# A change to a kernel

A Trainium2 kernel in raw Bass for eight cores. Each change is traced through the code before it is run; then its result is given, and at the end why.

## The inputs

From the reference program:

~~~python
kernel_name = 'mk_seq_postln_d1_jaxref_1024_c9778b'
def setup_inputs(seed: int = 0):
    np.random.seed(seed)
    _w = jnp.asarray
    def _L0_attn_setup():
        import jax, jax.numpy as jnp
        import numpy as np
        HEADS = 16
        DIM_HEAD = 64
        WINDOW = 128
        LOOK_BACKWARD = 1
        LOOK_FORWARD = 0
        THETA = 10000.0
        PAD_VALUE = -1
        def look_around(x, backward, forward, pad_value, axis):
            w = x.shape[axis]
            size = backward + forward + 1
            pads = [(0, 0)] * x.ndim
            pads[axis] = (backward, forward)
            p = jnp.pad(x, pads, constant_values=pad_value)
            segs = [jax.lax.slice_in_dim(p, s, s + w, axis=axis) for s in range(size)]
            return jnp.concatenate(segs, axis=axis + 1)
        def rotate_half(t):
            t1, t2 = jnp.split(t, 2, axis=-1)
            return jnp.concatenate([-t2, t1], axis=-1)
        key = jax.random.key(seed)
        k1, k2, k3 = jax.random.split(key, 3)
        dim = 1024
        x = jax.random.normal(k1, (4, 4096, dim), dtype=jnp.float32)
        W_qkv = jax.random.normal(k2, (dim, 3 * HEADS * DIM_HEAD), dtype=jnp.float32) * dim ** (-0.5)
        W_out = jax.random.normal(k3, (HEADS * DIM_HEAD, dim), dtype=jnp.float32) * (HEADS * DIM_HEAD) ** (-0.5)
        return {'x': x, 'W_qkv': W_qkv, 'W_out': W_out}
    _L0_attn_in = _L0_attn_setup()
    def _L0_ffn_setup():
        import jax, jax.numpy as jnp
        import numpy as np
        DIM = 1024
        HIDDEN = 3072
        SCALE = 1.0 / 127.0
        def _dequant(w_int, dtype):
            return w_int.astype(dtype) * jnp.asarray(SCALE, dtype)
        key = jax.random.key(seed)
        k_x, k_g, k_u, k_d = jax.random.split(key, 4)
        x = jax.random.normal(k_x, (4, 2048, DIM), dtype=jnp.float32)
        w_gate = jax.random.randint(k_g, (HIDDEN, DIM), -127, 128, dtype=jnp.int32)
        w_up = jax.random.randint(k_u, (HIDDEN, DIM), -127, 128, dtype=jnp.int32)
        w_down = jax.random.randint(k_d, (DIM, HIDDEN), -127, 128, dtype=jnp.int32)
        return {'x': x, 'w_gate': w_gate, 'w_up': w_up, 'w_down': w_down}
    _L0_ffn_in = _L0_ffn_setup()
    _d = {
        "L0_attn_x": _L0_attn_in["x"],
        "L0_attn_W_qkv": _L0_attn_in["W_qkv"],
        "L0_attn_W_out": _L0_attn_in["W_out"],
        "L0_ffn_w_gate": _L0_ffn_in["w_gate"],
        "L0_ffn_w_up": _L0_ffn_in["w_up"],
        "L0_ffn_w_down": _L0_ffn_in["w_down"],
    }
    _x0 = _d["L0_attn_x"]
    _d["L0_attn_x"] = jax.random.normal(jax.random.fold_in(jax.random.key(seed), 1), (16, 2048, 1024), dtype=_x0.dtype)
    del _x0
    return _d
~~~

## The kernel

This version passes the check below. Parts that the changes do not touch are left out, as marked.

~~~python
import numpy as np
import ml_dtypes
import concourse.bass as bass
import concourse.mybir as mybir
from concourse.bass_utils import run_bass_kernel_spmd
from contextlib import ExitStack
F32 = mybir.dt.float32
F16 = mybir.dt.float16
BF16 = mybir.dt.bfloat16
I32 = mybir.dt.int32
AF = mybir.ActivationFunctionType
ALU = mybir.AluOpType
NCORES = 8
B, S, D = 16, 2048, 1024
H, DH, WS = 16, 64, 128
HID = 3072
SEQ_PER_CORE = B // NCORES
TOK = SEQ_PER_CORE * S
TILE = 512
NT = TOK // TILE
TPS = NT // SEQ_PER_CORE
WPT = TILE // WS
DC = D // 128
HC = HID // 128
NPAIR = 8
NQKV = 24
LEAD = 7
ORDER = [0, 1, 2, 16, 17, 18, 19] + list(range(3, 16)) + [20, 21, 22, 23]
PLACE = {g: k for k, g in enumerate(ORDER)}
SLOT = {(22 * k) // 16: ORDER[LEAD + k] for k in range(NQKV - LEAD)}
SLOT_1 = {hc: 12 + hc for hc in range(4)}
SLOT_1.update({8 + 2 * k: 16 + k for k in range(8)})
AMONG_0 = {0: [(0, 10), (0, 11)], 1: [(0, 12), (0, 13)], 2: [(0, 14), (0, 15)],
           4: [(1, 0)], 5: [(1, 1)], 6: [(1, 2)], 7: [(1, 3)]}
FREE_1 = [2, 2, 7, 8, 9, 10, 13, 14]
THETA = 10000.0
ESHIFT = 5.0
EPS = 1e-5
QKV_BANK = [0, 1, 2, 3] + [(4, 6, 7, 5)[i % 4] for i in range(20)]
QKV_BANK_1 = [6, 7, 6, 7, 0, 4, 0, 4, 0, 4, 6, 7, 5, 4] + [(6, 7, 5, 4)[i % 4] for i in range(10)]
QK_BANK_0 = [4, 5, 6, 7, 4, 5, 6, 7] + [6, 7] * 4
V_BANKS_0 = [4, 5, 6, 7, 0, 1, 2, 3]
D_BANK = [6, 7, 6, 7, 6, 7, 6, 7]
QUARTER_BANK = [7, 0]
O_BANK = [[7, 6], [7, 6], [7, 6], [6, 7]]
def bank_of(t, i):
    if t == 0:
        return QK_BANK_0[i]
    return QKV_BANK_1[i] if t == 1 else QKV_BANK[PLACE[i]]
def gu_bank(t, hc):
    if t == NT - 1 and 2 <= hc < 4:
        return 6 if hc == 2 else 4
    return 2 * (hc % 2)
def slot_of(t):
    return SLOT if t else SLOT_1
def unit_of(t, u):
    if t == 0:
        return 2 * (u // 2 % 2) + u % 2, u // 4
    return u // 4, u % 4
def _host_tables():
    inv_freq = 1.0 / THETA ** (np.arange(0, DH, 2, dtype=np.float64) / DH)
    d_in_head = np.arange(128) % 64
    freq_p = inv_freq[d_in_head % 32]
    ang = np.arange(S, dtype=np.float64)[None, :] * freq_p[:, None]
    sign = np.where(d_in_head < 32, -1.0, 1.0)[:, None]
    cs = np.stack([np.cos(ang).reshape(128, TPS, TILE), (np.sin(ang) * sign).reshape(128, TPS, TILE)], axis=2)
    j = np.arange(128)[:, None]
    i = np.arange(128)[None, :]
    tabs = {
        "cs": np.ascontiguousarray(cs.transpose(1, 0, 2, 3).reshape(TPS, 128, 2 * TILE)).astype(np.float16),
        "mask": np.concatenate([(j >= i), (j <= i)], axis=1).astype(np.float16) * np.float16(65504.0),
        "id16": np.eye(128).astype(np.float16),
        "idbf": np.eye(128).astype(ml_dtypes.bfloat16),
    }
    consts = np.zeros((128, 8), dtype=np.float32)
    consts[:, 0] = -ESHIFT
    consts[:, 1] = 1.0 / 127.0
    consts[:, 2] = 1.0 / (127.0 * 127.0)
    consts[:, 3] = EPS
    consts[:, 4] = -0.5
    consts[:, 5] = DH ** (-0.5)
    tabs["consts"] = consts
    return tabs
def build_core_program():
    nc = bass.Bass("TRN2", target_bir_lowering=False)
    x_fm = nc.dram_tensor("x_fm", [SEQ_PER_CORE, D, S], F32, kind="ExternalInput").ap()
    x_tm = nc.dram_tensor("x_tm", [SEQ_PER_CORE, S, D], F32, kind="ExternalInput").ap()
    wqk_d = nc.dram_tensor("wqk_d", [16, 128, 1024], F32, kind="ExternalInput").ap()
    wv_d = nc.dram_tensor("wv_d", [8, 128, 1024], F32, kind="ExternalInput").ap()
    wo_d = nc.dram_tensor("wo_d", [8, 128, 1024], F32, kind="ExternalInput").ap()
    wgu_d = nc.dram_tensor("wgu_d", [HC, 128, 2048], I32, kind="ExternalInput").ap()
    wd_d = nc.dram_tensor("wd_d", [HC, 128, 1024], I32, kind="ExternalInput").ap()
    out_tm = nc.dram_tensor("out_tm", [SEQ_PER_CORE, S, D], F32, kind="ExternalOutput").ap()
    cst = {k: nc.inline_tensor(v, "c_" + k).ap() for k, v in _host_tables().items()}
    with ExitStack() as top:
        sb = lambda name, shape, dt: top.enter_context(nc.sbuf_tensor(name, shape, dt))
        consts = sb("consts", [128, 8], F32)
        mask = sb("mask", [128, 256], F16)
        id16 = sb("id16", [128, 128], F16)
        idbf = sb("idbf", [128, 128], BF16)
        cs = sb("cs", [128, 2 * TILE], F16)
        wv = sb("wv", [128, 8 * 1024], F16)
        wo = sb("wo", [128, 8 * 1024], F16)
        wd = sb("wd", [128, HC * 1024], BF16)
        gu = [sb(f"gu{i}", [128, 2048], BF16) for i in range(3)]
        qk = [sb(f"qk{i}", [128, 1024], F16) for i in range(3)]
        h_sb = sb("h_sb", [128, HC * TILE], BF16)
        x16 = sb("x16", [128, DC * TILE], F16)
        q_sb = sb("q_sb", [128, DC * TILE], F16)
        k_sb = sb("k_sb", [128, DC * 640], F16)
        vhat = sb("vhat", [128, 5 * 1040], F16)
        qraw = [sb(f"qraw{i}", [128, 1024], F16) for i in range(2)]
        rotb = [sb(f"rotb{i}", [128, 1024], F16) for i in range(2)]
        pt = [sb(f"pt{i}", [128, 1024], F16) for i in range(2)]
        attn_tm = sb("attn_tm", [128, 1024], F16)
        attn_fm = sb("attn_fm", [128, 1024], F16)
# ... lines 117 to 126 left out
        ag2 = sb("ag2", [128, 2], F32)
        rs2 = sb("rs2", [128, 2], F32)
        ps = lambda name, shape: top.enter_context(nc.psum_tensor(name, shape, F32))
        sc = ps("sc", [128, 2048])
        pvb = ps("pvb", [128, 1024])
        dn = ps("dn", [128, 1024])
        def bank(b):
            if b < 4:
                return sc[:, b * 512:(b + 1) * 512]
            if b < 6:
                return pvb[:, (b - 4) * 512:(b - 3) * 512]
            return dn[:, (b - 6) * 512:(b - 5) * 512]
        names = ["const", "tab", "ones", "x16a", "x16b", "x1", "wo", "wd", "xt0_ld2", "xt0_ld3",
                 "qk_mm", "v_mm", "s_mm", "pv_mm", "t_mm", "o_mm", "ty_mm", "g_mm", "u_mm", "d_mm",
                 "qk_ev", "v_ev", "exp", "t_ev", "ty_ev", "y_turn", "silu", "ln1", "rstd1", "ln2", "rstd2",
                 "rope_c", "rope_s", "rope", "mask", "rec", "nrm", "r1", "bn1", "ag1", "y", "h",
                 "r2", "bn2", "ag2", "fin", "carry"]
        names += [f"{n}{i}" for n in ("gu_ld", "qk_ld") for i in range(3)]
        names += [f"{n}{i}" for n in ("rot", "xt_ld", "out_st") for i in range(2)]
        names += [f"q0_ld{i}" for i in range(16)]
        names += [f"g0_ld{i}" for i in range(12)]
        names += [f"gx{i}" for i in range(6)]
        names += [f"rot0_{i}" for i in range(8)] + [f"wv{i}" for i in range(DC)]
        G = {n: top.enter_context(nc.semaphore("s_" + n)) for n in names}
        gu_ld = [G[f"gu_ld{i}"] for i in range(3)]
        qk_ld = [G[f"qk_ld{i}"] for i in range(3)]
        rot = [G[f"rot{i}"] for i in range(2)]
        xt_ld = [G[f"xt_ld{i}"] for i in range(2)]
        out_st = [G[f"out_st{i}"] for i in range(2)]
# ... lines 156 to 159 left out
        rot0 = [G[f"rot0_{i}"] for i in range(8)]
# ... lines 161 to 165 left out
        spare += [y_fm.ap().bitcast(F16)[:, i * 1024:(i + 1) * 1024] for i in range(4)]
        spare += [r2[i // 2].ap().bitcast(F16)[:, (i % 2) * 1024:(i % 2 + 1) * 1024] for i in range(4)]
        def raw_of(t, j):
            if t == 0 and j >= 2:
                return spare[2 * j - 4]
            return spare[2 * j + 4] if t == 1 and j in (2, 3) else qraw[j % 2].ap()
        def rot_of(t, j):
            if t == 0 and j >= 2:
                return spare[2 * j - 3]
            return spare[2 * j + 5] if t == 1 and j in (2, 3) else rotb[j % 2].ap()
        def rot_done(t, j):
            if t == 0:
                return rot0[j], 64
            if t == 1:
                return (rot0[j], 128) if j in (2, 3) else (rot[j % 2], 64 * (1 if j < 2 else j // 2))
            return rot[j % 2], 64 * (3 + 4 * (t - 2) + j // 2 + 1)
        wd16 = wd.ap().bitcast(F16)
        attn0 = [wd16[:, (20 + i) * 1024:(21 + i) * 1024] for i in range(WPT)]
        pt_of = lambda t, u: wd16[:, (16 + u % 4) * 1024:(17 + u % 4) * 1024] if t == 0 and u % 4 >= 2 else pt[u % 2].ap()
        attn0_w = wd16[:, 20480:24576].rearrange("p (w c) -> p w c", w=WPT)
        x1_home = [qk[0], qk[1], qk[2], attn_tm]
        def x_of(t, dc):
            if t == 1:
                return x1_home[dc // 2][:, (dc % 2) * TILE:(dc % 2 + 1) * TILE]
            return x16[:, dc * TILE:(dc + 1) * TILE]
        gx_home = [x16.ap().bitcast(BF16)[:, i * 2048:(i + 1) * 2048] for i in range(2)]
        gx_home += [wv.ap().bitcast(BF16)[:, i * 2048:(i + 1) * 2048] for i in range(4)]
# ... lines 193 to 205 left out
        sinb = cs[:, TILE:2 * TILE].unsqueeze(1).broadcast_to([128, 2, TILE])
        maskb = mask.ap().unsqueeze(1).broadcast_to([128, 4, 256])
        def ring(n):
            hc = n - HC * (NT - 1)
            return n if hc < 0 else HC * (NT - 1) + 3 * (hc // 9) + hc % 9
        def in_gx(t, hc):
            return t == NT - 1 and hc % 9 >= 3
        def rows_of(t, w):
            c0 = (t % TPS) * TILE + w * 128
            return t // TPS, c0, c0 + 128
        def on_tensor(e):
            def qkv(t, i):
                dst = bank(bank_of(t, i))
                if i == 0 and t:
                    if t == 1:
                        e.wait_ge(G["x1"], 16 * 4)
                    else:
                        e.wait_ge(G["x16a"], 16 * t)
                        e.wait_ge(G["x16b"], 16 * t)
                if t > 1 and PLACE[i] in (5, 6):
                    e.wait_ge(G["r1"], 8 * (t - 1) + PLACE[i] + 2)
                if t == 0:
                    if i < 4:
                        e.wait_ge(G["v_ev"], i + 1)
                    else:
                        e.wait_ge(G["qk_ev"], i - 3 if i < 8 else i - 1)
                elif t == 1 and i < 14:
                    if i in (4, 5):
                        e.wait_ge(G["exp"] if i == 4 else G["nrm"], 15 if i == 4 else 8)
                    elif i < 10:
                        e.wait_ge(G["qk_ev"], 15 + i)
                    elif i < 12:
                        e.wait_ge(G["r1"], i - 3)
                    elif i == 12:
                        e.wait_ge(G["ty_ev"], 4)
                    else:
                        e.wait_ge(G["qk_ev"], 26)
                elif t == 1 or PLACE[i] >= 8:
                    last = i - 4 if t == 1 else ORDER[PLACE[i] - 4]
                    if last < 16:
                        e.wait_ge(G["qk_ev"], 16 * t + last + 1)
                    else:
                        e.wait_ge(G["v_ev"], 8 * t + last - 15)
                if i < 16:
                    if t < 2:
                        wt = q0_home[i]
                        e.wait_ge(q0_ld[i], 16)
                    else:
                        n = 16 * (t - 2) + i
                        wt = qk[n % 3]
                        e.wait_ge(qk_ld[n % 3], 16 * (n // 3 + 1))
                    for dc in range(DC):
                        mm = e.matmul(out=dst, lhsT=wt[:, dc * 128:(dc + 1) * 128],
                                      rhs=x_of(t, dc),
                                      start=(dc == 0), stop=(dc == DC - 1))
                    mm.then_inc(G["qk_mm"], 1)
                else:
                    w, half = (i - 16) // 2, i % 2
                    for dc in range(DC):
                        mm = e.matmul(out=dst, lhsT=x_of(t, dc)[:, w * 128:(w + 1) * 128],
                                      rhs=wv[:, dc * 1024 + half * 512:dc * 1024 + (half + 1) * 512],
                                      start=(dc == 0), stop=(dc == DC - 1))
                    mm.then_inc(G["v_mm"], 1)
            def first_values():
                for dc in range(DC):
                    if dc == 0:
                        e.wait_ge(G["x16a"], 16)
                    elif dc == 4:
                        e.wait_ge(G["x16b"], 16)
                    e.wait_ge(wv_ld[dc], 16)
                    for b in V_BANKS_0:
                        w, half = b // 2, b % 2
                        mm = e.matmul(out=bank(b), lhsT=x16[:, dc * TILE + w * 128:dc * TILE + (w + 1) * 128],
                                      rhs=wv[:, dc * 1024 + half * 512:dc * 1024 + (half + 1) * 512],
                                      start=(dc == 0), stop=(dc == DC - 1))
                        if dc == DC - 1:
                            mm.then_inc(G["v_mm"], 1)
            def scores(t, u):
                w, g = unit_of(t, u)
                sb0 = (u % 2) * 1024
                if t == 0 and u % 4 == 0:
                    e.wait_ge(G["rope"], u // 2 + 2)
                if t == 0 and u >= 2:
                    e.wait_ge(G["exp"], u - 1)
                if u < 2 and t:
                    e.wait_ge(G["h"], 24 * t - 1 + u)
                for pp in range(2):
                    c = 2 * g + pp
                    for blk in range(2):
                        if blk == 0 and w == 0 and t % TPS == 0:
                            continue
                        for sub in range(2):
                            o0 = sb0 + sub * 512 + pp * 256 + blk * 128
                            k0 = c * 640 + (w + blk) * 128
                            q0 = c * TILE + w * 128
                            mm = e.matmul(out=sc[:, o0:o0 + 128],
                                          lhsT=k_sb[sub * 64:sub * 64 + 64, k0:k0 + 128],
                                          rhs=q_sb[sub * 64:sub * 64 + 64, q0:q0 + 128],
                                          start=True, stop=True)
                mm.then_inc(G["s_mm"], 1)
            def pv(t, p):
                e.wait_ge(G["mask"], 16 * t + 2 * p + 2)
                for u in (2 * p, 2 * p + 1):
                    w, g = unit_of(t, u)
                    for hh in range(4):
                        hd = 4 * g + hh
                        pc = (hh % 2) * 512 + (hh // 2) * 256
                        o0 = (u % 2) * 512 + hh * 128
                        for blk in range(2):
                            only = w == 0 and t % TPS == 0
                            if blk == 0 and only:
                                continue
                            mm = e.matmul(out=pvb[:, o0:o0 + 65],
                                          lhsT=pt_of(t, u)[:, pc + blk * 128:pc + (blk + 1) * 128],
                                          rhs=v4[:, w + blk, hd, :],
                                          start=(blk == 0 or only), stop=(blk == 1))
                mm.then_inc(G["pv_mm"], 1)
            def down(t, p, c0, c1):
                w, half = p // 2, p % 2
# ... lines 325 to 339 left out
                if c1 == HC:
                    mm.then_inc(G["d_mm"], 1)
            def down_quarters(t):
                for q in range(2):
                    for hc in range(HC):
                        mm = e.matmul(out=bank(QUARTER_BANK[q])[:, 0:256],
                                      lhsT=h_sb[:, hc * TILE + 384:hc * TILE + 512],
                                      rhs=wd[:, hc * 1024 + 512 + q * 256:hc * 1024 + 768 + q * 256],
                                      start=(hc == 0), stop=(hc == HC - 1))
                    mm.then_inc(G["d_mm"], 1)
            def d_bank_free(t, p):
                if t == NT:
                    if p >= 2:
                        e.wait_ge(G["r2"], 8 * (t - 1) + p - 1)
                    return
                if p == 2:
                    e.wait_ge(G["r2"], 8 * (t - 1) + 1)
                elif p >= 3:
                    e.wait_ge(G["r1"], 8 * t + p - 2)
            def transp(t, w):
                e.wait_ge(G["nrm"], 8 * t + 2 * w + 2 if t else 7 + w // 2)
                src = attn_tm if t else attn0[w]
                dst = tr16_0[w % 2] if t == 0 else tr16
                if t == 0 and w == 0:
                    e.wait_ge(G["exp"], 15)
                for dc in range(DC):
                    mm = e.transpose(out=dst[:, dc * 128:(dc + 1) * 128],
                                     in_=src[:, dc * 128:(dc + 1) * 128], identity=id16[:])
                mm.then_inc(G["t_mm"], 1)
            def outp(t, w):
                e.wait_ge(G["t_ev"], 4 * t + w + 1)
                if t == 0 and w == 0:
                    e.wait_ge(G["wo"], 16 * 8)
                for half in range(2):
                    if t == 0:
                        if w == 0:
                            e.wait_ge(G["qk_ev"], 20 - half)
                        else:
                            e.wait_ge(G["r1"], 2 * w - 1 + half if w < 3 else 6 - half)
# ... lines 379 to 382 left out
                    for f in range(DC):
                        mm = e.matmul(out=bank(O_BANK[w][half]), lhsT=attn_fm[:, f * 128:(f + 1) * 128],
                                      rhs=wo[:, f * 1024 + half * 512:f * 1024 + (half + 1) * 512],
                                      start=(f == 0), stop=(f == DC - 1))
                    mm.then_inc(G["o_mm"], 1)
            def y_transp(t, w):
                e.wait_ge(G["y"], 4 * t + w + 1)
                if t == 0 and 0 < w < 3:
                    e.wait_ge(G["ty_ev"], w)
                dst = ty_bank(t, w)
                for dc in range(DC):
                    mm = e.transpose(out=dst[:, dc * 128:(dc + 1) * 128],
                                     in_=y_tm[:, w * 1024 + dc * 128:w * 1024 + (dc + 1) * 128],
                                     identity=idbf[:])
                mm.then_inc(G["ty_mm"], 1)
            def gate_up(t, hc, w0=0, w1=WPT):
                n = 24 * t + hc
# ... lines 400 to 416 left out
                else:
                    r = ring(n)
                    wt = gu[r % 3]
                    e.wait_ge(gu_ld[r % 3], 16 * (r // 3 - 3))
                for part in range(2):
                    for dc in range(DC):
                        mm = e.matmul(out=bank(b0 + part)[:, w0 * 128:w1 * 128],
                                      lhsT=wt[:, part * 1024 + dc * 128:part * 1024 + (dc + 1) * 128],
                                      rhs=y_fm[:, dc * TILE + w0 * 128:dc * TILE + w1 * 128],
                                      start=(dc == 0), stop=(dc == DC - 1))
                    if w1 == WPT:
                        mm.then_inc(G["g_mm"] if part == 0 else G["u_mm"], 1)
            e.wait_ge(G["const"], 16 * 4)
            first_values()
            for i in range(10):
                qkv(0, i)
            e.wait_ge(G["v_ev"], 8)
            for p in range(NPAIR):
                scores(0, 2 * p)
                scores(0, 2 * p + 1)
                if p:
                    pv(0, p - 1)
                for t, i in AMONG_0.get(p, []):
                    qkv(t, i)
            transp(0, 0)
            pv(0, 7)
            qkv(1, 4)
            outp(0, 0)
            transp(0, 1)
            qkv(1, 5)
            outp(0, 1)
            transp(0, 2)
            y_transp(0, 0)
            qkv(1, 6)
            outp(0, 2)
            transp(0, 3)
            y_transp(0, 1)
# ... lines 454 to 465 left out
            for t in range(1, NT + 1):
                prev = t - 1
                if t == NT:
# ... lines 469 to 473 left out
                    break
                e.wait_ge(G["v_ev"], 8 * (t + 1))
                e.wait_ge(G["rope"], 8 * (t + 1))
                for p in range(NPAIR):
# ... lines 478 to 529 left out
        def on_scalar(e):
            def qkv_out(t, i):
                src = bank(bank_of(t, i))
                if i < 16:
                    j = i // 2
                    e.wait_ge(G["qk_mm"], 16 * t + i + 1)
                    if i % 2 == 0 and t:
                        e.wait_ge(G["rope"], 8 * t + j - 1 if t > 1 else FREE_1[j])
                    e.copy(out=raw_of(t, j)[:, (i % 2) * 512:(i % 2 + 1) * 512], in_=src).then_inc(G["qk_ev"], 1)
                else:
                    w, half = (i - 16) // 2, i % 2
                    e.wait_ge(G["v_mm"], 8 * t + i - 15)
                    e.copy(out=v4[:, 1 + w, 8 * half:8 * half + 8, 0:64],
                           in_=src.rearrange("p (h c) -> p h c", h=8)).then_inc(G["v_ev"], 1)
            def exp(t, u):
                sb0 = (u % 2) * 1024
                e.wait_ge(G["s_mm"], 16 * t + u + 1)
                if unit_of(t, u)[0] == 0 and t % TPS == 0:
                    e.activation(out=pt_of(t, u).rearrange("p (x c) -> p x c", c=256)[:, :, 128:256],
                                 in_=sc[:, sb0:sb0 + 1024].rearrange("p (x c) -> p x c", c=256)[:, :, 128:256],
                                 func=AF.Exp, bias=consts[:, 0:1],
                                 scale=consts[:, 5:6]).then_inc(G["exp"], 1)
                else:
                    e.activation(out=pt_of(t, u), in_=sc[:, sb0:sb0 + 1024], func=AF.Exp,
                                 bias=consts[:, 0:1], scale=consts[:, 5:6]).then_inc(G["exp"], 1)
            def t_out(t, w):
                e.wait_ge(G["t_mm"], 4 * t + w + 1)
                e.copy(out=attn_fm[:], in_=tr16 if t else tr16_0[w % 2]).then_inc(G["t_ev"], 1)
            def ty_out(t, w):
                e.wait_ge(G["ty_mm"], ty_count(t) if w == 3 else w + 1)
                e.copy(out=y3[:, :, w * 128:(w + 1) * 128],
                       in_=ty_bank(t, w).rearrange("p (c n) -> p c n", c=DC)).then_inc(G["ty_ev"], 1)
            def rstd_1(t, w):
                n = 4 * t + w
                e.wait_ge(G["ag1"], n + 1)
                e.activation(out=rs1[:, 0:1], in_=ag1[:, 1:2], func=AF.Ln,
                             bias=consts[:, 3:4]).then_inc(G["ln1"], 1)
                e.wait_ge(G["ln1"], n + 1)
                e.activation(out=rs1[:, 1:2], in_=rs1[:, 0:1], func=AF.Exp,
                             scale=consts[:, 4:5]).then_inc(G["rstd1"], 1)
            def rstd_2(t, w):
                n = 4 * t + w
                e.wait_ge(G["ag2"], n + 1)
                e.activation(out=rs2[:, 0:1], in_=ag2[:, 1:2], func=AF.Ln,
                             bias=consts[:, 3:4]).then_inc(G["ln2"], 1)
                e.wait_ge(G["ln2"], n + 1)
                e.activation(out=rs2[:, 1:2], in_=rs2[:, 0:1], func=AF.Exp,
                             scale=consts[:, 4:5]).then_inc(G["rstd2"], 1)
            def silu(t, hc):
                n = 24 * t + hc
                e.wait_ge(G["g_mm"], n + 1)
                if n >= 2:
                    e.wait_ge(G["h"], n - 1)
                e.activation(out=a_sb[hc % 2], in_=bank(gu_bank(t, hc)), func=AF.Silu,
                             scale=consts[:, 1:2]).then_inc(G["silu"], 1)
            e.wait_ge(G["const"], 16 * 4)
            e.wait_ge(G["ones"], 1)
            for n, b in enumerate(V_BANKS_0):
                e.wait_ge(G["v_mm"], n + 1)
                e.copy(out=v4[:, 1 + b // 2, 8 * (b % 2):8 * (b % 2) + 8, 0:64],
                       in_=bank(b).rearrange("p (h c) -> p h c", h=8)).then_inc(G["v_ev"], 1)
            for i in range(10):
                qkv_out(0, i)
            for p in range(NPAIR):
                exp(0, 2 * p)
                exp(0, 2 * p + 1)
                for t, i in AMONG_0.get(p, []):
                    qkv_out(t, i)
            t_out(0, 0)
            qkv_out(1, 4)
            t_out(0, 1)
            qkv_out(1, 5)
            rstd_1(0, 0)
            t_out(0, 2)
# ... lines 604 to 654 left out
        def on_vector(e):
            def rope_dst(j):
                g = j // 2
                if j % 2 == 0:
                    return k3[:, 2 * g:2 * g + 2, 128:640]
                return q3[:, 2 * g:2 * g + 2, :]
            def rope_cos(t, j):
                if j == 0:
                    e.wait_ge(G["tab"], 16 * (t + 1))
                e.wait_ge(G["qk_ev"], 16 * t + 2 * j + 2)
                e.tensor_tensor(out=rope_dst(j), in0=raw_of(t, j).rearrange("p (c n) -> p c n", c=2),
                                in1=cosb, op=ALU.mult).then_inc(G["rope_c"], 1)
            def rope_sin(t, j):
                n = 8 * t + j
                rb = rot_of(t, j).rearrange("p (c n) -> p c n", c=2)
                e.wait_ge(*rot_done(t, j))
                e.tensor_tensor(out=rb, in0=rb, in1=sinb, op=ALU.mult).then_inc(G["rope_s"], 1)
                e.wait_ge(G["rope_s"], n + 1)
                e.tensor_tensor(out=rope_dst(j), in0=rope_dst(j), in1=rb, op=ALU.add).then_inc(G["rope"], 1)
            def mask_p(t, u):
                e.wait_ge(G["exp"], 16 * t + u + 1)
                p3 = pt_of(t, u).rearrange("p (x c) -> p x c", c=256)
                if unit_of(t, u)[0] == 0 and t % TPS == 0:
                    e.tensor_tensor(out=p3[:, :, 128:256], in0=p3[:, :, 128:256], in1=maskb[:, :, 128:256],
                                    op=ALU.min).then_inc(G["mask"], 1)
                else:
                    e.tensor_tensor(out=p3, in0=p3, in1=maskb, op=ALU.min).then_inc(G["mask"], 1)
            def norm_p(t, p):
                n = 8 * t + p
                e.wait_ge(G["pv_mm"], n + 1)
                e.reciprocal(out=recb.ap().unsqueeze(2), in_=pv3[:, :, 64:65]).then_inc(G["rec"], 1)
                e.wait_ge(G["rec"], n + 1)
                half = p % 2
                if t == 0:
                    g = p // 2
                    e.tensor_tensor(out=attn0_w[:, 2 * half:2 * half + 2, 256 * g:256 * g + 256].rearrange(
                                        "p w (h c) -> p w h c", h=4),
                                    in0=pv3[:, :, 0:64].rearrange("p (w h) c -> p w h c", w=2),
                                    in1=recb.ap().rearrange("p (w h) -> p w h", w=2).unsqueeze(3).broadcast_to(
                                        [128, 2, 4, 64]),
                                    op=ALU.mult).then_inc(G["nrm"], 1)
                    return
                e.tensor_tensor(out=attn_tm[:, half * 512:(half + 1) * 512].rearrange("p (h c) -> p h c", h=8),
                                in0=pv3[:, :, 0:64], in1=recb.ap().unsqueeze(2).broadcast_to([128, 8, 64]),
                                op=ALU.mult).then_inc(G["nrm"], 1)
            def res_1(t, w, half):
                n = 4 * t + w
# ... lines 702 to 707 left out
                if t == 0 and w and half == 0:
                    e.wait_ge(G["y"], n)
                e.wait_ge(G["o_mm"], 2 * n + half + 1)
                e.tensor_tensor(out=r1[:, hs], in0=bank(O_BANK[w][half]), in1=xw[:, hs],
                                op=ALU.add).then_inc(G["r1"], 1)
# ... lines 713 to 717 left out
            def y_norm(t, w):
                n = 4 * t + w
                e.wait_ge(G["rstd1"], n + 1)
                e.tensor_scalar(out=y_tm[:, w * 1024:(w + 1) * 1024], in0=r1[:], scalar1=ag1[:, 0:1],
                                scalar2=rs1[:, 1:2], op0=ALU.subtract, op1=ALU.mult).then_inc(G["y"], 1)
            def res_2(t, p):
                w, half = p // 2, p % 2
                n = 4 * t + w
                hs = slice(half * 512, (half + 1) * 512)
                if half == 0 and n >= 2:
                    e.wait_ge(out_st[n % 2], 16 * (n // 2))
                e.wait_ge(G["d_mm"], 8 * t + p + 1)
                e.scalar_tensor_tensor(out=r2[n % 2][:, hs], in0=bank(D_BANK[p]), scalar=consts[:, 2:3],
                                       in1=y_tm[:, w * 1024 + half * 512:w * 1024 + (half + 1) * 512],
                                       op0=ALU.mult, op1=ALU.add).then_inc(G["r2"], 1)
                e.wait_ge(G["r2"], 8 * t + p + 1)
                e.bn_stats(out=st2[:, 6 * half:6 * half + 6], in_=r2[n % 2][:, hs]).then_inc(G["bn2"], 1)
# ... lines 735 to 737 left out
            def final(t, w):
                n = 4 * t + w
                e.wait_ge(G["rstd2"], n + 1)
                e.tensor_scalar(out=r2[n % 2][:], in0=r2[n % 2][:], scalar1=ag2[:, 0:1],
                                scalar2=rs2[:, 1:2], op0=ALU.subtract, op1=ALU.mult).then_inc(G["fin"], 1)
            def last_rows():
                n = 4 * NT - 1
                e.wait_ge(out_st[1], 16 * (n // 2))
                for k, (c0, c1, b) in enumerate([(0, 512, 6), (512, 768, QUARTER_BANK[0]), (768, 1024, QUARTER_BANK[1])]):
                    e.wait_ge(G["d_mm"], 2 * n + 1 + k)
                    e.scalar_tensor_tensor(out=r2[1][:, c0:c1], in0=bank(b)[:, 0:c1 - c0], scalar=consts[:, 2:3],
                                           in1=y_tm[:, 3 * 1024 + c0:3 * 1024 + c1],
                                           op0=ALU.mult, op1=ALU.add).then_inc(G["r2"], 1)
                    e.wait_ge(G["r2"], 2 * n + 1 + k)
                    for q in range(c0 // 256, c1 // 256):
# ... lines 753 to 756 left out
                for half in range(2):
                    hs = slice(half * 512, (half + 1) * 512)
                    e.tensor_scalar(out=r2[1][:, hs], in0=r2[1][:, hs], scalar1=ag2[:, 0:1],
                                    scalar2=rs2[:, 1:2], op0=ALU.subtract, op1=ALU.mult).then_inc(G["fin"], 1)
            def h_mul(t, hc):
                n = 24 * t + hc
                e.wait_ge(G["silu"], n + 1)
                e.wait_ge(G["u_mm"], n + 1)
                e.tensor_tensor(out=h_sb[:, hc * TILE:(hc + 1) * TILE], in0=a_sb[hc % 2],
                                in1=bank(gu_bank(t, hc) + 1), op=ALU.mult).then_inc(G["h"], 1)
            def carry():
                e.tensor_copy(out=k3[:, :, 0:128], in_=k3[:, :, 512:640]).then_inc(G["carry"], 1)
                e.tensor_copy(out=vhat[:, 0:1040], in_=vhat[:, 4160:5200]).then_inc(G["carry"], 1)
            def rope_among(t, hc):
                if t == 1 and hc == 0:
                    rope_sin(1, 4)
                    rope_cos(1, 5)
                if t == 1 and hc == 1:
                    rope_sin(1, 5)
                one, two = slot_of(t - 1).get(hc - 1, 0), slot_of(t - 1).get(hc - 2, 0)
                if one % 2 == 1 and one < 16:
                    rope_cos(t, one // 2)
                if two % 2 == 1 and two < 16:
                    rope_sin(t, two // 2)
            e.memset(vhat.ap().rearrange("p (x c) -> p x c", c=65)[:, :, 64:65], 1.0).then_inc(G["ones"], 1)
            for j in range(2):
                rope_cos(0, j)
                rope_sin(0, j)
            rope_cos(0, 2)
            rope_cos(0, 3)
            for p in range(NPAIR):
                if p:
                    norm_p(0, p - 1)
                mask_p(0, 2 * p)
                mask_p(0, 2 * p + 1)
                if p == 0:
                    rope_sin(0, 2)
                    rope_cos(0, 4)
                    rope_sin(0, 3)
                if p == 1:
                    rope_cos(0, 5)
                if p == 2:
                    rope_sin(0, 4)
                    rope_sin(0, 5)
                if p == 3:
                    rope_cos(0, 6)
                if p == 4:
                    rope_sin(0, 6)
                    rope_cos(0, 7)
                if p == 5:
                    rope_sin(0, 7)
                if p == 6:
                    carry()
            norm_p(0, 7)
            for w in range(WPT):
                res_1(0, w, 0)
                res_1(0, w, 1)
                y_norm(0, w)
                rope_cos(1, w)
                rope_sin(1, w)
            rope_cos(1, 4)
            for hc in range(HC):
                h_mul(0, hc)
# ... lines 820 to 861 left out
        def on_gpsimd(e):
            def x16_load(t, k):
                s, c0 = t // TPS, (t % TPS) * TILE
                e.dma_start(out=x16.ap().rearrange("p (c n) -> p c n", c=DC)[:, 4 * k:4 * k + 4, :],
                            in_=x_fm[s, 512 * k:512 * (k + 1), c0:c0 + TILE].rearrange(
                                "(c p) n -> p c n", p=128)).then_inc(G["x16b"] if k else G["x16a"], 16)
            def xt_load(n):
                s, a, b = rows_of(n // 4, n % 4)
                if n == 2:
                    e.dma_start(out=xt0[0], in_=x_tm[s, a:b, :]).then_inc(G["xt0_ld2"], 16)
                    return
                if n == 3:
                    e.dma_start(out=xt0[1], in_=x_tm[s, a:b, :]).then_inc(G["xt0_ld3"], 16)
                    return
                if n >= 2:
                    e.wait_ge(G["r1"], 2 * (n - 1))
                e.dma_start(out=xt[n % 2][:], in_=x_tm[s, a:b, :]).then_inc(xt_ld[n % 2], 16)
            def qk_load(t, i):
                n = 16 * (t - 2) + i
                if n >= 3:
                    e.wait_ge(G["qk_mm"], 32 + n - 2)
                e.dma_start(out=qk[n % 3][:], in_=wqk_d[i]).then_inc(qk_ld[n % 3], 16)
            def gu_load(n):
                r = ring(n)
                if n >= 15:
                    e.wait_ge(G["u_mm"], n - 8 if n > r else n - 2)
                elif n == 14:
                    e.wait_ge(G["r1"], 8)
                else:
                    e.wait_ge(G["qk_mm"], 32)
                e.dma_start(out=gu[r % 3][:], in_=wgu_d[n % HC]).then_inc(gu_ld[r % 3], 16)
            def gx_load(hc):
                if hc >= 9:
                    e.wait_ge(G["u_mm"], HC * (NT - 1) + hc - 8)
                e.dma_start(out=gx_home[hc % 9 - 3], in_=wgu_d[hc]).then_inc(G[f"gx{hc % 9 - 3}"], 16)
            def wd_load(i):
                e.wait_ge(G["u_mm"], i // 2 + 1)
                e.dma_start(out=wd[:, i * 1024:(i + 1) * 1024], in_=wd_d[i]).then_inc(G["wd"], 16)
            def wv_load(dc):
                e.dma_start(out=wv[:, dc * 1024:(dc + 1) * 1024], in_=wv_d[dc]).then_inc(wv_ld[dc], 16)
            def g0_loads(a, b):
                for hc in range(a, b):
                    e.dma_start(out=g0_home[hc], in_=wgu_d[hc]).then_inc(g0_ld[hc], 16)
# ... lines 905 to 918 left out
            g0_loads(0, 9)
            e.wait_ge(G["pv_mm"], 8)
            g0_loads(9, 10)
            e.wait_ge(G["t_mm"], 4)
            g0_loads(10, 12)
            for hc in range(HC):
# ... lines 925 to 931 left out
            for t in range(1, NT):
                nxt = t + 1 < NT
                xt_load(4 * t)
                for i in range(3):
                    gu_load(24 * t + i)
                e.wait_ge(G["s_mm"], 16 * t + 1)
                xt_load(4 * t + 1)
                if nxt:
# ... lines 940 to 948 left out
                else:
                    e.wait_ge(G["qk_mm"], 16 * NT)
                    e.wait_ge(G["v_mm"], 8 * NT)
                    for i in range(6):
                        gx_load(3 + i)
# ... lines 954 to 962 left out
        def on_sync(e):
            def rotate(t, j):
                e.wait_ge(G["qk_ev"], 16 * t + 2 * j + 2)
                raw, turned = raw_of(t, j), rot_of(t, j)
                done = rot_done(t, j)[0]
                for r0 in (0, 64):
                    e.dma_start(out=turned[r0:r0 + 32, :], in_=raw[r0 + 32:r0 + 64, :]).then_inc(done, 16)
                    e.dma_start(out=turned[r0 + 32:r0 + 64, :], in_=raw[r0:r0 + 32, :]).then_inc(done, 16)
            def tab_load(t):
                if t:
                    e.wait_ge(G["rope"], 8 * t)
                e.dma_start(out=cs[:], in_=cst["cs"][t % TPS]).then_inc(G["tab"], 16)
            def store(t, w):
                n = 4 * t + w
                s, a, b = rows_of(t, w)
                e.wait_ge(G["fin"], n + 1)
                e.dma_start(out=out_tm[s, a:b, :], in_=r2[n % 2][:]).then_inc(out_st[n % 2], 16)
            def turn_y(t, w):
                e.wait_ge(G["y"], 4 * t + w + 1)
                e.dma_start(out=y3[:, :, w * 128:(w + 1) * 128], in_=y_tm[:, w * 1024:(w + 1) * 1024],
                            transpose=True).then_inc(G["y_turn"], 16)
            e.dma_start(out=consts[:], in_=cst["consts"]).then_inc(G["const"], 16)
            e.dma_start(out=mask[:], in_=cst["mask"]).then_inc(G["const"], 16)
            e.dma_start(out=id16[:], in_=cst["id16"]).then_inc(G["const"], 16)
            e.dma_start(out=idbf[:], in_=cst["idbf"]).then_inc(G["const"], 16)
            tab_load(0)
            for j in range(8):
                rotate(0, j)
            for t in range(NT):
                nxt = t + 1 < NT
                if nxt:
                    tab_load(t + 1)
                if t:
                    for w in range(WPT):
                        store(t - 1, w)
                        if w < 3:
                            turn_y(t, w)
                if nxt:
                    for j in range(8):
                        rotate(t + 1, j)
            for w in range(WPT - 1):
                store(NT - 1, w)
# ... lines 1005 to 1019 left out
_NC_CACHE = {}
def _get_program():
    if "nc" not in _NC_CACHE:
        _NC_CACHE["nc"] = build_core_program()
    return _NC_CACHE["nc"]
# ... lines 1025 to 1061 left out
~~~

## The check

Each version is built for the chip and then run in the instruction-level simulator with its race detector on. The run must end, and the outputs must be finite and agree with the reference within bounds. A version can fail by a data race, a semaphore race, a deadlock, NaN or inf, wrong values, a read of memory that it has not written, or a refusal by the build. The simulator fills memory that was never written with NaN and refuses most reads of bytes that still belong to an earlier tile.

## Change 1, to the kernel above

~~~diff
--- before.py
+++ after.py
@@ -30,8 +30,10 @@
 SLOT = {(22 * k) // 16: ORDER[LEAD + k] for k in range(NQKV - LEAD)}
 SLOT_1 = {hc: 12 + hc for hc in range(4)}
 SLOT_1.update({8 + 2 * k: 16 + k for k in range(8)})
-AMONG_0 = {0: [(0, 10), (0, 11)], 1: [(0, 12), (0, 13)], 2: [(0, 14), (0, 15)],
+AMONG_0 = {0: [(0, 8), (0, 9)], 1: [(0, 10), (0, 11)], 2: [(0, 12), (0, 13)], 3: [(0, 14), (0, 15)],
            4: [(1, 0)], 5: [(1, 1)], 6: [(1, 2)], 7: [(1, 3)]}
+TURN_0 = {0: (1, 0), 1: (2, 2), 3: (3, 4)}
+ROPE_0 = [0, 1, 3, 2, 4, 5, 6, 7]
 FREE_1 = [2, 2, 7, 8, 9, 10, 13, 14]
 THETA = 10000.0
 ESHIFT = 5.0
@@ -71,6 +73,7 @@
         "mask": np.concatenate([(j >= i), (j <= i)], axis=1).astype(np.float16) * np.float16(65504.0),
         "id16": np.eye(128).astype(np.float16),
         "idbf": np.eye(128).astype(ml_dtypes.bfloat16),
+        "swap": np.eye(128)[np.arange(128) ^ 32].astype(np.float16),
     }
     consts = np.zeros((128, 8), dtype=np.float32)
     consts[:, 0] = -ESHIFT
@@ -98,6 +101,7 @@
         mask = sb("mask", [128, 256], F16)
         id16 = sb("id16", [128, 128], F16)
         idbf = sb("idbf", [128, 128], BF16)
+        swap = sb("swap", [128, 128], F16)
         cs = sb("cs", [128, 2 * TILE], F16)
         wv = sb("wv", [128, 8 * 1024], F16)
         wo = sb("wo", [128, 8 * 1024], F16)
@@ -137,7 +141,7 @@
                 return pvb[:, (b - 4) * 512:(b - 3) * 512]
             return dn[:, (b - 6) * 512:(b - 5) * 512]
         names = ["const", "tab", "ones", "x16a", "x16b", "x1", "wo", "wd", "xt0_ld2", "xt0_ld3",
-                 "qk_mm", "v_mm", "s_mm", "pv_mm", "t_mm", "o_mm", "ty_mm", "g_mm", "u_mm", "d_mm",
+                 "qk_mm", "v_mm", "turn", "s_mm", "pv_mm", "t_mm", "o_mm", "ty_mm", "g_mm", "u_mm", "d_mm",
                  "qk_ev", "v_ev", "exp", "t_ev", "ty_ev", "y_turn", "silu", "ln1", "rstd1", "ln2", "rstd2",
                  "rope_c", "rope_s", "rope", "mask", "rec", "nrm", "r1", "bn1", "ag1", "y", "h",
                  "r2", "bn2", "ag2", "fin", "carry"]
@@ -280,6 +284,13 @@
                                       start=(dc == 0), stop=(dc == DC - 1))
                         if dc == DC - 1:
                             mm.then_inc(G["v_mm"], 1)
+            def turn(j):
+                e.wait_ge(G["qk_ev"], 2 * j + 2)
+                e.wait_ge(G["v_ev"], 8)
+                for i in range(2):
+                    mm = e.matmul(out=bank(TURN_0[j][1] + i), lhsT=swap[:], rhs=raw_of(0, j)[:, i * 512:(i + 1) * 512],
+                                  start=True, stop=True)
+                mm.then_inc(G["turn"], 1)
             def scores(t, u):
                 w, g = unit_of(t, u)
                 sb0 = (u % 2) * 1024
@@ -305,6 +316,8 @@
                 mm.then_inc(G["s_mm"], 1)
             def pv(t, p):
                 e.wait_ge(G["mask"], 16 * t + 2 * p + 2)
+                if t == 0 and p == 0:
+                    e.wait_ge(G["rope_s"], ROPE_0.index(3) + 1)
                 for u in (2 * p, 2 * p + 1):
                     w, g = unit_of(t, u)
                     for hh in range(4):
@@ -426,11 +439,12 @@
                                       start=(dc == 0), stop=(dc == DC - 1))
                     if w1 == WPT:
                         mm.then_inc(G["g_mm"] if part == 0 else G["u_mm"], 1)
-            e.wait_ge(G["const"], 16 * 4)
+            e.wait_ge(G["const"], 16 * 5)
             first_values()
-            for i in range(10):
+            for i in range(8):
                 qkv(0, i)
-            e.wait_ge(G["v_ev"], 8)
+                if i in (2, 4):
+                    turn(i // 2 - 1)
             for p in range(NPAIR):
                 scores(0, 2 * p)
                 scores(0, 2 * p + 1)
@@ -438,6 +452,8 @@
                     pv(0, p - 1)
                 for t, i in AMONG_0.get(p, []):
                     qkv(t, i)
+                    if (t, i) == (0, 8):
+                        turn(3)
             transp(0, 0)
             pv(0, 7)
             qkv(1, 4)
@@ -582,13 +598,14 @@
                     e.wait_ge(G["h"], n - 1)
                 e.activation(out=a_sb[hc % 2], in_=bank(gu_bank(t, hc)), func=AF.Silu,
                              scale=consts[:, 1:2]).then_inc(G["silu"], 1)
-            e.wait_ge(G["const"], 16 * 4)
+            e.wait_ge(G["const"], 16 * 5)
+            e.copy(out=rs2[:, 0:1], in_=consts[:, 0:1])
             e.wait_ge(G["ones"], 1)
             for n, b in enumerate(V_BANKS_0):
                 e.wait_ge(G["v_mm"], n + 1)
                 e.copy(out=v4[:, 1 + b // 2, 8 * (b % 2):8 * (b % 2) + 8, 0:64],
                        in_=bank(b).rearrange("p (h c) -> p h c", h=8)).then_inc(G["v_ev"], 1)
-            for i in range(10):
+            for i in range(8):
                 qkv_out(0, i)
             for p in range(NPAIR):
                 exp(0, 2 * p)
@@ -665,10 +682,17 @@
                 e.tensor_tensor(out=rope_dst(j), in0=raw_of(t, j).rearrange("p (c n) -> p c n", c=2),
                                 in1=cosb, op=ALU.mult).then_inc(G["rope_c"], 1)
             def rope_sin(t, j):
-                n = 8 * t + j
+                n = 8 * t + (j if t else ROPE_0.index(j))
                 rb = rot_of(t, j).rearrange("p (c n) -> p c n", c=2)
-                e.wait_ge(*rot_done(t, j))
-                e.tensor_tensor(out=rb, in0=rb, in1=sinb, op=ALU.mult).then_inc(G["rope_s"], 1)
+                if t == 0 and j in TURN_0:
+                    k, b = TURN_0[j]
+                    e.wait_ge(G["turn"], k)
+                    turned = pvb[:, 0:1024] if b == 4 else sc[:, b * 512:b * 512 + 1024]
+                    e.tensor_tensor(out=rb, in0=turned.rearrange("p (c n) -> p c n", c=2), in1=sinb,
+                                    op=ALU.mult).then_inc(G["rope_s"], 1)
+                else:
+                    e.wait_ge(*rot_done(t, j))
+                    e.tensor_tensor(out=rb, in0=rb, in1=sinb, op=ALU.mult).then_inc(G["rope_s"], 1)
                 e.wait_ge(G["rope_s"], n + 1)
                 e.tensor_tensor(out=rope_dst(j), in0=rope_dst(j), in1=rb, op=ALU.add).then_inc(G["rope"], 1)
             def mask_p(t, u):
@@ -790,19 +814,19 @@
                 mask_p(0, 2 * p)
                 mask_p(0, 2 * p + 1)
                 if p == 0:
+                    rope_sin(0, 3)
                     rope_sin(0, 2)
+                if p == 1:
                     rope_cos(0, 4)
-                    rope_sin(0, 3)
-                if p == 1:
+                if p == 2:
                     rope_cos(0, 5)
-                if p == 2:
                     rope_sin(0, 4)
+                if p == 3:
                     rope_sin(0, 5)
-                if p == 3:
                     rope_cos(0, 6)
                 if p == 4:
+                    rope_cos(0, 7)
                     rope_sin(0, 6)
-                    rope_cos(0, 7)
                 if p == 5:
                     rope_sin(0, 7)
                 if p == 6:
@@ -985,9 +1009,11 @@
             e.dma_start(out=mask[:], in_=cst["mask"]).then_inc(G["const"], 16)
             e.dma_start(out=id16[:], in_=cst["id16"]).then_inc(G["const"], 16)
             e.dma_start(out=idbf[:], in_=cst["idbf"]).then_inc(G["const"], 16)
+            e.dma_start(out=swap[:], in_=cst["swap"]).then_inc(G["const"], 16)
             tab_load(0)
             for j in range(8):
-                rotate(0, j)
+                if j not in TURN_0:
+                    rotate(0, j)
             for t in range(NT):
                 nxt = t + 1 < NT
                 if nxt:
~~~

### Trace

1. Hunks in order.
- `AMONG_0` now starts at (0,8); new `TURN_0` (j 0, 1, 3 go to banks 0-1, 2-3, 4-5, counts 1, 2, 3) and `ROPE_0`.
- New `swap` table, SBUF tile `swap` [128,128] F16 (256 bytes per partition), semaphore `turn`.
- `turn(j)`: two matmuls, `swap` times `raw_of(0, j)`, into PSUM.
- `pv(0,0)` waits `rope_s` ≥ 3.
- TensorE: `const` 80; leading `qkv` 0..7; `turn(0)` after i=2, `turn(1)` after i=4, `turn(3)` after (0,8); the `v_ev` 8 wait is removed.
- ScalarE: `const` 80; a copy into `rs2[:, 0:1]`; leading `qkv_out` 0..7.
- `rope_sin`: n by `ROPE_0`; for j in `TURN_0` it reads PSUM.
- VectorE tile-0 rope order changed.
- Sync: fifth `const` DMA; `rotate(0, j)` skipped for 0, 1, 3.

2. Is `swap` right and loaded? Row k of `eye[arange ^ 32]` has its one in column k^32, so out[m] = raw[m^32]. That matches `rotate`: rows 0:32 take 32:64 and the reverse, likewise at 64. Five DMAs of 16 give 80, and TensorE waits 80 before any `turn`. N = 512 fp32 fills one bank, with `start=True`. The `tensor_tensor` has one PSUM input, and the Trainium skill's "PSUM — Partial Sum Buffer" allows VectorE one.

3. Are the turn banks free? Banks 0-3 last held values, evacuated at `v_ev` 5..8 (`V_BANKS_0`); `turn` waits `v_ev` 8, which also replaces the removed wait for all later TensorE work. `turn(0)` needs `qk_ev` 2 and `turn(1)` needs 4; both follow the `qkv` that feed them. Banks 4, 5 last held `qkv(0,4)` and `qkv(0,5)`, evacuated at `qk_ev` 5, 6; `turn(3)` waits 8. Later tile-0 and early tile-1 `qkv` use 6, 7.

4. Do `scores` overwrite turned data early? `scores(0,0)` waits `rope` ≥ 0//2+2 = 2. These are the adds of `rope_sin(0,0)` and `rope_sin(0,1)`, each behind its `rope_s` wait, so banks 0-3 have been read. `pv(0,0)` writes banks 4, 5 after `rope_s` 3, which is `rope_sin(0,3)`, the reader of `pvb`. Both hazards are closed.

5. Counts. VectorE issues `rope_sin` in the order 0, 1, 3, 2, 4, 5, 6, 7, equal to `ROPE_0`, so each n+1 matches. `scores` u=4 waits `rope` 4 (j 0, 1, 3, 2; g=1 needs 2, 3), u=8 waits 6, u=12 waits 8. `rot0[0]`, `[1]`, `[3]` stay 0 in tile 0.

6. `rot_done(1, j)` returns `(rot0[j], 128)` for j in (2, 3). For j=2, `rotate(0,2)` gives 4×16 = 64 and `rotate(1,2)` gives 64 more: 128. For j=3, `rotate(0,3)` is now skipped by `if j not in TURN_0`, so `rot0[3]` receives only `rotate(1,3)`: 64. `done = rot_done(t, j)[0]` in `rotate` is the only printed increment. `rope_sin(1, 3)`, in the loop `for w in range(WPT)` at w=3, takes the else branch (t = 1) and runs `e.wait_ge(rot0[3], 128)`. The value stops at 64, so VectorE waits there for ever. This holds on every schedule that reaches that line.

7. Is there an earlier hang in tile 0? Running the new order:
- p=0: TensorE `scores` 0, 1, `qkv(0,8)` (`qk_ev` 7), `turn(3)` (`qk_ev` 8), `qkv(0,9)`. ScalarE has copied 0..7 before `exp`. VectorE: `mask_p` 0, 1, `rope_sin(0,3)` (`turn` 3), `rope_sin(0,2)` (`rot0[2]` 64).
- p=1: `scores` 2, 3 wait `exp` 1, 2; `pv(0,0)`; `qkv` 10, 11 (`qk_ev` 9, 10). `rope_cos(0,4)` needs `qk_ev` 10, from p=0.
- p=2: `scores` 4 needs `rope` 4, met at p=0. `rope_cos(0,5)` needs `qk_ev` 12, copied in p=1.
- p=3: `rope_sin(0,5)` gives `rope` 6; it sits after `mask_p` 6, 7, which need only `scores` 6, 7.
- p=4: `scores` 8 needs `rope` 6, met. `rope_cos(0,7)` needs `qk_ev` 16, copied in p=3. `qkv_out(1,0)` waits `rope` 2.
- p=5: `rope_sin(0,7)` gives `rope` 8 before `scores` 12.
No cycle appears in tile 0.

8. Is there an earlier race? `pv(0,1)` rewrites `pvb` after `mask` 4, and VectorE issues `norm_p(0,0)` before `mask_p(0,2)`; that order is unchanged by the diff. `rb` for j=0, 1 (`rotb`) is now written by VectorE rather than by DMA, and read by the add after `rope_s`. `rope_dst` is written by `rope_cos` before the sin multiply whose completion the add waits on.

9. TensorE now reads `qraw[0]` and `qraw[1]`. They are overwritten by `qkv_out(1,0)` to `(1,3)`, which wait `qk_mm` 17 and up (later matmuls; the Trainium skill's "TensorE: Matmul & The Clock Gate" says matmuls finish in program order) and `rope` 2. `rotate(1,0)` writes `rotb[0]` after `qk_ev` 18, behind `rope` 2. `raw_of(0,3)` = `spare[2]` is read by `turn(3)` after `qk_ev` 8; its later users are left out.

10. The new ScalarE copy reads `consts` after the wait for 80 and writes `rs2[:, 0:1]` with no increment. The next printed writer is `rstd_2`, far later on the same queue, after many ScalarE waits and behind tile-1 work on VectorE; it lies beyond the stall of step 6. Sync: with `rotate(0,0)` gone, its first wait is `qk_ev` 6, and `tab_load(1)` still waits `rope` 8.

11. The spare list, parts of `on_gpsimd`, `res_1` and the SBUF total are left out, so the 256 added bytes cannot be summed and waits there are not traced.

12. Weighing: the new PSUM uses are closed by `v_ev` 8, `qk_ev` 8, `turn` 1 to 3, `rope` 2 and `rope_s` 3. The unsignalled copy and the space growth are possible concerns only. The certain fault is step 6: `rot0[3]` reaches 64 while `rope_sin(1,3)` waits for 128, and `rope_cos(1,4)`, `h_mul` and everything downstream stall behind it. The forecast is a deadlock.

Verdict before the run: it deadlocks (chance of passing: 2 in 100).

### Result

The version deadlocked.

~~~text
DeadlockException: Deadlock detected!
simulate(): machine quiescent with 5 timeline(s) still parked — deadlock:
  Core 0: DVE is stuck at I-11956 (EventSemaphore, just before kernel.py:695): s_rot0_3 (Sem197) is 64 and must be >= 128. Everything found on this core that adds to it has run; SP I-14876 (DMACopy, kernel.py:994) is the last in program order.
  Core 0: PE is stuck at I-871 (EventSemaphore, just before kernel.py:436): s_h (Sem142) is 0 and must be >= 1. DVE I-11964 (TensorTensor, kernel.py:789) would add 1, but comes 8 instructions after I-11956, where DVE is stuck; 191 more instructions would add to it.
  Core 0: SP is stuck at I-14887 (EventSemaphore, just before kernel.py:993): s_qk_ev (Sem121) is 28 and must be >= 30. ACT I-10294 (TensorCopy, kernel.py:554) would add 1, but comes 1 instruction after I-10293, where ACT is stuck; 99 more instructions would add to it.
  Core 0: PL is stuck at I-14162 (EventSemaphore, just before kernel.py:923): s_u_mm (Sem119) is 2 and must be >= 3. PE I-888 (Matmult, kernel.py:436) would add 1, but comes 17 instructions after I-871, where PE is stuck; 189 more instructions would add to it.
  Core 0: ACT is stuck at I-10293 (EventSemaphore, just before kernel.py:554): s_rope (Sem134) is 11 and must be >= 13. DVE I-11959 (TensorTensor, kernel.py:697) would add 1, but comes 3 instructions after I-11956, where DVE is stuck; 52 more instructions would add to it.
~~~

## Trying a fix

Step 6 found this fault: DVE, parked on s_rot0_3 at 64 with 128 required, is `rope_sin(1, 3)`. The repair must make `rot_done` expect 64 wherever `TURN_0` skips tile 0's rotation; j=2 keeps 128. The other four parked engines wait downstream of DVE.

~~~diff
--- before.py
+++ after.py
@@ -182,5 +182,5 @@
                 return rot0[j], 64
             if t == 1:
-                return (rot0[j], 128) if j in (2, 3) else (rot[j % 2], 64 * (1 if j < 2 else j // 2))
+                return (rot0[j], 64 if j in TURN_0 else 128) if j in (2, 3) else (rot[j % 2], 64 * (1 if j < 2 else j // 2))
             return rot[j % 2], 64 * (3 + 4 * (t - 2) + j // 2 + 1)
         wd16 = wd.ap().bitcast(F16)
~~~

For j=3 the 64 now comes only from the four DMAs of `rotate(1, 3)`, so the wait is met and still covers the whole buffer. `rot[0]` and `rot[1]` never counted tile 0, so their totals stand. The remaining risk is a later race that the stall hid, over the `spare` slots or the unsignalled copy into `rs2`; the printed `rope` waits and ScalarE's later waits, on TensorE work that itself waited for `v_ev` 8, make that unlikely. Chance of passing: 88 in 100.

The patched version passed the check.

The run confirms that a target of 64 for j = 3 clears the stall and that no later race or deadlock shows in the simulator; the patched version was not run on a chip. It is a cure: the wait still requires the full count of the four DMAs that fill the buffer. Nothing of the change is given up, and no other printed target counts a skipped rotation. The forecast's view of the `spare` slots rested partly on left-out lines.

## Why change 1 failed

A wait for a count passes only if the increments still issued can reach its target. Here the rule comes from the code: one `rotate` call makes four DMAs, each with `.then_inc(done, 16)`. Before the change, `rotate(0, 3)` and `rotate(1, 3)` fed the same semaphore, and together their 128 met the fixed target in `rot_done`.

A chip would hang as well (not run): the Trainium skill's "Debugging Trainium Hangs" lists unsatisfiable semaphore waits as a cause of hangs.

The trace in hindsight. Step 6 decided it and holds, on printed lines alone.

Step 11 rested on left-out lines (the spare list and the SBUF total), and step 9 on unseen later users of `spare[2]`. The result settles the space doubt, since the version built, and it bears out step 7: the stall came past the part of tile 0 traced there. The unsignalled copy into `rs2[:, 0:1]` and the 256 bytes per partition of `swap`, the concerns of step 12, are both still in the patched version, which passed, so the check objects to neither.

To carry over. When a change drops some calls that increment a cumulative semaphore, recount every later wait target on that semaphore, including those computed for the next tile in an untouched helper such as `rot_done`.
